# SBUF buffer sharing and double-buffered partial-sum loads in the two-layer graph kernel

A Trainium2 kernel in raw Bass, reviewed for correctness before it was run.

## The reference

~~~python
import numpy as np
import jax
import jax.numpy as jnp
def _softmax(x, axis=-1):
    return jax.nn.softmax(x, axis=axis)
def _gelu(x):
    return jax.nn.gelu(x, approximate=True)
def _silu(x):
    return jax.nn.silu(x)
def _sigmoid(x):
    return jax.nn.sigmoid(x)
def _layernorm(x, axis=-1, eps=1e-05):
    m = jnp.mean(x, axis=axis, keepdims=True)
    v = jnp.var(x, axis=axis, keepdims=True)
    return (x - m) / jnp.sqrt(v + eps)
def _scatter_add(tgt, idx, src, axis=0):
    return tgt.at[idx].add(src)
def _segment_sum(src, seg, n):
    return jax.ops.segment_sum(src, seg, n)
kernel_name = 'mk_adj_resnorm_d2_adj_r2_64f22c'
def setup_inputs(seed: int=0):
    np.random.seed(seed)
    _w = jnp.asarray
    def _rec_inputs():
        import jax
        import jax.numpy as jnp
        _gk = jax.random.key(seed)
        x = -0.0005207 + 1.001 * jax.random.normal(jax.random.fold_in(_gk, 1), (8192, 128), jnp.float32)
        _a = jax.random.bernoulli(jax.random.fold_in(_gk, 2), 0.000488281, (8192, 8192))
        _a = jnp.logical_or(_a, jnp.swapaxes(_a, -1, -2))
        _a = jnp.logical_or(_a, jnp.eye(8192, dtype=bool))
        _af = _a.astype(jnp.float32)
        _af = _af * jax.random.uniform(jax.random.fold_in(_gk, 3), (8192, 8192), jnp.float32, 0.05, 1)
        adj = _af
        return (x, adj)
    x, adj = _rec_inputs()
    def _L0_gnn_setup():
        import jax, jax.numpy as jnp
        import numpy as np
        N, F, OUT = (4096, 128, 128)
        key = jax.random.key(seed)
        k1, k2, k3, k4 = jax.random.split(key, 4)
        features = jax.random.normal(k1, (N, F), dtype=jnp.float32)
        adj = jax.random.uniform(k2, (N, N), dtype=jnp.float32)
        gain = float(np.sqrt(2.0))
        b_n = gain * np.sqrt(6.0 / (F + F))
        neigh_W = jax.random.uniform(k3, (F, F), dtype=jnp.float32, minval=-b_n, maxval=b_n)
        b_l = gain * np.sqrt(6.0 / (2 * F + OUT))
        lin_W = jax.random.uniform(k4, (OUT, 2 * F), dtype=jnp.float32, minval=-b_l, maxval=b_l)
        return {'features': features, 'adj': adj, 'neigh_W': neigh_W, 'lin_W': lin_W}
    _L0_gnn_all = _L0_gnn_setup()
    _L0_gnn_in = {k: v for k, v in _L0_gnn_all.items() if k in ('neigh_W', 'lin_W')}
    del _L0_gnn_all
    def _L1_gnn_setup():
        import jax, jax.numpy as jnp
        import numpy as np
        N_NODES = 8192
        D_FEAT = 128
        key = jax.random.key(seed)
        k1, k2, k3, k4 = jax.random.split(key, 4)
        X = jax.random.normal(k1, (N_NODES, D_FEAT), dtype=jnp.float32)
        A_hat = jax.random.uniform(k2, (N_NODES, N_NODES), dtype=jnp.float32) / N_NODES
        w = jax.random.uniform(k3, (N_NODES,), dtype=jnp.float32)
        W_agg = jax.random.normal(k4, (D_FEAT, D_FEAT), dtype=jnp.float32) / np.sqrt(D_FEAT)
        return {'X': X, 'A_hat': A_hat, 'w': w, 'W_agg': W_agg}
    _L1_gnn_all = _L1_gnn_setup()
    _L1_gnn_in = {k: v for k, v in _L1_gnn_all.items() if k in ('w', 'W_agg')}
    del _L1_gnn_all
    return {'x': x, 'adj': adj, 'L0_gnn_neigh_W': _L0_gnn_in['neigh_W'], 'L0_gnn_lin_W': _L0_gnn_in['lin_W'], 'L1_gnn_w': _L1_gnn_in['w'], 'L1_gnn_W_agg': _L1_gnn_in['W_agg']}
def reference(x, adj, L0_gnn_neigh_W, L0_gnn_lin_W, L1_gnn_w, L1_gnn_W_agg):
    import jax
    import jax.numpy as jnp
    def _L0_gnn_ref(features, adj, neigh_W, lin_W):
        import jax, jax.numpy as jnp
        import numpy as np
        N, F, OUT = (4096, 128, 128)
        h = features @ neigh_W.T
        deg = adj.sum(axis=1, keepdims=True) + 1.0
        h = adj @ h / deg
        z = jnp.concatenate([features, h], axis=-1) @ lin_W.T
        return z
    def _L1_gnn_ref(X, A_hat, w, W_agg):
        import jax, jax.numpy as jnp
        import numpy as np
        N_NODES = 8192
        D_FEAT = 128
        agg = jnp.matmul(jnp.matmul(A_hat, X), W_agg)
        agg = jax.nn.relu(agg)
        s = jax.nn.sigmoid(w)[:, None]
        return s * agg + (1.0 - s) * X
    x = _layernorm(x + _L0_gnn_ref(x, adj, L0_gnn_neigh_W, L0_gnn_lin_W), axis=-1)
    x = _layernorm(x + _L1_gnn_ref(x, adj, L1_gnn_w, L1_gnn_W_agg), axis=-1)
    return x
_drawn_inputs = setup_inputs
def setup_inputs(seed=0):
    import zlib
    import numpy as np
    out = dict(_drawn_inputs(seed))
    spreads = {}
    factors = {}
    for name, (base, spread) in spreads.items():
        noise = np.random.default_rng([zlib.crc32(name.encode()), seed]).standard_normal(out[name].shape)
        drawn = base * np.exp(spread * noise) if base else spread * noise
        out[name] = jnp.asarray(drawn.astype(out[name].dtype))
    for name, factor in factors.items():
        out[name] = (out[name] * factor).astype(out[name].dtype)
    return out
~~~

## The kernel before

This version passed the check below.

~~~python
from contextlib import ExitStack
import concourse.bass as bass
from concourse import mybir
ALU = mybir.AluOpType
ACT = mybir.ActivationFunctionType
F32 = mybir.dt.float32
F32R = mybir.dt.float32r
P = 128
NODES = 8192
FEAT = 128
LAST = FEAT - 1
BLOCK = 512
CHUNKS = NODES // P
BLOCKS = NODES // BLOCK
SUBS = BLOCK // P
TILE_CHUNKS = SUBS
TILES = CHUNKS // TILE_CHUNKS
TILE_COLS = TILE_CHUNKS * BLOCK
RING = 4
LATE_SLOTS = 4
PIECE_CHUNKS = 2
PIECE_COLS = PIECE_CHUNKS * BLOCK
TILE_PIECES = TILE_CHUNKS // PIECE_CHUNKS
HI_BUFS = 4
LO_BUFS = 2
QUARTERS = NODES // TILE_COLS
BANK_CHUNKS = 2
H_FILLS = CHUNKS // BANK_CHUNKS
QUARTER_FILLS = H_FILLS // QUARTERS
H_BANKS = 5
EPS = 1e-5
MOST_SHARED = 8
GROUPS = [(b, b + 1, b) for b in range(MOST_SHARED)] + [(MOST_SHARED, BLOCKS, MOST_SHARED)]
FIRST_SHARING = 1
LOOP_FIRST = MOST_SHARED
ACT_STEPS = {4: "copy sums", 6: "copy partial", 8: "part", 14: "std", 18: "x1 hi"}
PE_TURN = 1
DVE_STEPS = {1: "add partial", 2: "residual", 3: "inverse", 4: "y", 5: "moments", 7: "normalise", 9: "x1 lo"}
PARTIAL_LOAD = 6
def graph_two_layers(nc, adj_tiles, xT, neigh_W, lin_WT, w_nodes, W_agg, partials, out):
    with ExitStack() as ctx:
        def sb(name, shape, dt=F32):
            return ctx.enter_context(nc.sbuf_tensor(name, shape, dt))
        def bank(name):
            return ctx.enter_context(nc.psum_tensor(name, [P, BLOCK], F32))
        def sem(name):
            return ctx.enter_context(nc.semaphore(name))
        ring = sb("ring", [P, RING, TILE_COLS])
        with nc.sbuf_tensor("x_cols", [P, QUARTERS, TILE_COLS], F32) as x_cols:
            pass
        adj_hi = sb("adj_hi", [P, HI_BUFS, PIECE_COLS], F32R)
        adj_lo = sb("adj_lo", [P, LO_BUFS, TILE_COLS], F32R)
        with nc.sbuf_tensor("h_first_half", [P, CHUNKS // 2, 2, FEAT], F32):
            with nc.sbuf_tensor("late_ring", [P, LATE_SLOTS, TILE_COLS], F32) as late_ring:
                pass
        h = sb("h", [P, CHUNKS, 2, FEAT], F32R)
        h_hi, h_lo = h[:, :, 0, :], h[:, :, 1, :]
        x1_hi = sb("x1_hi", [P, CHUNKS, FEAT], F32R)
        x1_lo = sb("x1_lo", [P, CHUNKS, FEAT], F32R)
        neigh_w = sb("neigh_w", [P, FEAT])
        lin_w = sb("lin_w", [P, 2, FEAT])
        agg_w = sb("agg_w", [P, FEAT])
        w_sb = sb("w_sb", [P, CHUNKS])
        ident = sb("ident", [P, FEAT])
        g_raw = sb("g_raw", [P, FEAT])
        first_w = sb("first_w", [P, 2, FEAT])
        gate = sb("gate", [P, CHUNKS])
        keep = sb("keep", [P, CHUNKS])
        sumT = sb("sumT", [P, BLOCK])
        partial_out = sb("partial_out", [P, BLOCK])
        partial_in = sb("partial_in", [P, BLOCK])
        part = sb("part", [P, SUBS, FEAT])
        y = sb("y", [P, SUBS, FEAT])
        eps = sb("eps", [P, 1])
        inv_deg = sb("inv_deg", [P, SUBS])
        deg1 = sb("deg1", [P, SUBS])
        stats = sb("stats", [P, SUBS, 6])
        moments = sb("moments", [P, SUBS, 2])
        std = sb("std", [P, SUBS])
        rstd = sb("rstd", [P, SUBS])
        acc = [bank("acc0"), bank("acc1")]
        acc_partial = bank("acc_partial")
        turned = bank("turned")
        h_ps = [bank(f"h_ps{n}") for n in range(H_BANKS - 2)] + [acc[1], acc_partial]
        turned_v = turned[:, :].rearrange("p (s f) -> p s f", s=SUBS)
        weights_in = sem("weights_in")
        late_in = sem("late_in")
        quarter_in = [sem(f"quarter_in{q}") for q in range(QUARTERS)]
        tile_in = [sem(f"tile_in{r}") for r in range(RING + LATE_SLOTS)]
        gates_in = sem("gates_in")
        partial_stored = sem("partial_stored")
        partial_loaded = sem("partial_loaded")
        out_done = sem("out_done")
        ident_zero = sem("ident_zero")
        ident_made = sem("ident_made")
        ones_made = sem("ones_made")
        eps_made = sem("eps_made")
        g_summed = sem("g_summed")
        g_copied = sem("g_copied")
        g_shifted = sem("g_shifted")
        self_made = sem("self_made")
        gate_made = sem("gate_made")
        keep_made = sem("keep_made")
        h_summed = sem("h_summed")
        h_hi_made = sem("h_hi_made")
        h_lo_made = sem("h_lo_made")
        hi_made = sem("hi_made")
        lo_made = sem("lo_made")
        hi_used = sem("hi_used")
        tile_used = sem("tile_used")
        sum_copied = sem("sum_copied")
        sum_added = sem("sum_added")
        partial_copied = sem("partial_copied")
        turned_made = sem("turned_made")
        part_made = sem("part_made")
        deg_made = sem("deg_made")
        inv_made = sem("inv_made")
        residual_made = sem("residual_made")
        y_made = sem("y_made")
        stats_made = sem("stats_made")
        moments_made = sem("moments_made")
        std_made = sem("std_made")
        rstd_made = sem("rstd_made")
        normed_made = sem("normed_made")
        x1_hi_made = sem("x1_hi_made")
        x1_lo_made = sem("x1_lo_made")
        def all_blocks(engine, step):
            for layer in range(2):
                for first, end, shared in GROUPS:
                    if first < LOOP_FIRST:
                        for b in range(first, end):
                            step(layer, b, shared, b % 2)
                    else:
                        with engine.Fori(0, (end - first) // 2) as pair:
                            step(layer, pair * 2 + first, shared, 0)
                            step(layer, pair * 2 + (first + 1), shared, 1)
        def before(layer, b):
            if isinstance(b, int) and b == 0:
                return None if layer == 0 else (0, BLOCKS - 1)
            return layer, b - 1
        def number(layer, b):
            return b + layer * BLOCKS if layer else b
        def shares(b):
            return not isinstance(b, int) or b >= FIRST_SHARING
        def tile_order(layer, shared):
            return list(range(shared, TILES)) + (list(range(shared)) if layer == 0 else [])
        def tiles_before(layer, b, shared, per=1):
            if layer == 0:
                return b * (TILES // per)
            done = BLOCKS * TILES
            for first, end, s in GROUPS:
                if s == shared:
                    break
                done += (end - first) * (TILES - s)
            return b * ((TILES - shared) // per) + (done - first * (TILES - shared)) // per
        def known_before(layer, b, shared):
            return tiles_before(layer, b if isinstance(b, int) else LOOP_FIRST, shared)
        def buffer_of(layer, b, shared, n, count, per=1):
            return (known_before(layer, b, shared) * per + n) % count
        def slot_of(layer, b, shared, t):
            slots = RING + LATE_SLOTS * layer
            at = known_before(layer, b, shared) + t - layer * BLOCKS * TILES
            slot = at % slots
            memory = ring[:, slot, :] if slot < RING else late_ring[:, slot - RING, :]
            loads = at // slots + 1 + (BLOCKS * TILES // RING if layer and slot < RING else 0)
            if not isinstance(b, int):
                blocks_loads = (TILES if layer == 0 else TILES - shared) // slots
                loads = b * blocks_loads + (loads - LOOP_FIRST * blocks_loads)
            return slot, memory, loads
        block = ctx.enter_context(nc.Block())
        @block.sync
        def _(sp):
            sp.dma_start(neigh_w[:, :], neigh_W).then_inc(weights_in, 16)
            sp.dma_start(lin_w[:, :, :], lin_WT).then_inc(weights_in, 16)
            sp.dma_start(w_sb[:, :], w_nodes).then_inc(gates_in, 16)
            for q in range(QUARTERS):
                sp.dma_start(x_cols[:, q, :], xT[:, q * TILE_COLS:(q + 1) * TILE_COLS]).then_inc(quarter_in[q], 16)
            sp.dma_start(agg_w[:, :], W_agg).then_inc(late_in, 16)
            def load_block(layer, b, shared, parity):
                if layer == 1 and isinstance(b, int) and b == FIRST_SHARING:
                    sp.wait_ge(partial_stored, 16 * (BLOCKS - FIRST_SHARING))
                for t, tile in enumerate(tile_order(layer, shared)):
                    slot, memory, _ = slot_of(layer, b, shared, t)
                    if layer == 1 and isinstance(b, int) and b == 0 and RING <= t < RING + LATE_SLOTS:
                        sp.wait_ge(tile_used, (BLOCKS - 1) * TILES + TILES // 2)
                    elif not (before(layer, b) is None and t < RING):
                        back = RING if layer == 0 or (isinstance(b, int) and b == 0 and t < RING) else RING + LATE_SLOTS
                        sp.wait_ge(lo_made, tiles_before(layer, b, shared) + (t - back + 1))
                    sp.dma_start(memory, adj_tiles[b * TILES + tile, :, :]).then_inc(tile_in[slot], 16)
                    if layer == 1 and shares(b) and t == PARTIAL_LOAD:
                        sp.wait_ge(sum_added, b)
                        sp.dma_start(partial_in[:, :], partials[b - FIRST_SHARING, :, :]).then_inc(partial_loaded, 16)
            all_blocks(sp, load_block)
        @block.gpsimd
        def _(pool):
            nc.gpsimd.memset(ident[:, :], 0.0).then_inc(ident_zero, 1)
            nc.gpsimd.memset(eps[:, :], EPS).then_inc(eps_made, 1)
            nc.gpsimd.memset(h_hi[:, :, LAST:FEAT].bitcast(F32), 1.0)
            nc.gpsimd.memset(h_lo[:, :, LAST:FEAT].bitcast(F32), 0.0).then_inc(ones_made, 1)
            pool.wait_ge(ident_zero, 1)
            nc.gpsimd.affine_select(out=ident[:, :], in_=ident[:, :], compare_op=ALU.not_equal, fill=1.0, base=0,
                                    pattern=[[-1, FEAT]], channel_multiplier=1).then_inc(ident_made, 1)
            with pool.Fori(0, BLOCKS - FIRST_SHARING) as n:
                pool.wait_ge(partial_copied, n + 1)
                pool.dma_start(partials[n, :, :], partial_out[:, :]).then_inc(partial_stored, 16)
            pool.wait_ge(partial_stored, 16 * (BLOCKS - FIRST_SHARING))
            with pool.Fori(0, BLOCKS) as b:
                pool.wait_ge(normed_made, b + (BLOCKS + 1))
                pool.dma_start(out[:, bass.ds(b * SUBS, SUBS), :], y[:, :, :]).then_inc(out_done, 16)
            pool.wait_ge(out_done, 16 * BLOCKS)
        @block.scalar
        def _(act):
            act.wait_ge(gates_in, 16)
            nc.scalar.activation(gate[:, :], w_sb[:, :], ACT.Sigmoid).then_inc(gate_made, 1)
            act.wait_ge(g_summed, 1)
            nc.scalar.copy(g_raw[:, :], turned[:, 0:FEAT]).then_inc(g_copied, 1)
            for c in range(H_FILLS):
                act.wait_ge(h_summed, c + 1)
                src = h_ps[c % H_BANKS][:, :].rearrange("p (c w f) -> p c w f", c=BANK_CHUNKS, w=2)
                chunks = slice(c * BANK_CHUNKS, (c + 1) * BANK_CHUNKS)
                nc.scalar.copy(h_hi[:, chunks, 0:LAST], src[:, :, 0, 0:LAST])
                nc.scalar.copy(x1_hi[:, chunks, :], src[:, :, 1, :]).then_inc(h_hi_made, 1)
            act.wait_ge(eps_made, 1)
            def finish(layer, b, step, tiles_done):
                n = number(layer, b)
                if step == "copy sums" and layer == 0:
                    act.wait_ge(tile_used, tiles_done)
                    if not (isinstance(b, int) and b == 0):
                        act.wait_ge(turned_made, n)
                    nc.scalar.copy(sumT[:, :], acc_of(b)[:, :]).then_inc(sum_copied, 1)
                elif step == "copy partial" and layer == 0 and shares(b):
                    if not (isinstance(b, int) and b == FIRST_SHARING):
                        act.wait_ge(partial_stored, (b - FIRST_SHARING) * 16)
                    nc.scalar.copy(partial_out[:, :], acc_partial[:, :]).then_inc(partial_copied, 1)
                elif step == "part" and layer == 1:
                    act.wait_ge(turned_made, n + 1)
                    for s in range(SUBS):
                        done = nc.scalar.activation(part[:, s, :], turned_v[:, s, :], ACT.Relu,
                                                    scale=gate[:, bass.ds(b * SUBS + s, 1)])
                    done.then_inc(part_made, 1)
                elif step == "std":
                    act.wait_ge(moments_made, n + 1)
                    nc.scalar.activation(std[:, :], moments[:, :, 1], ACT.Sqrt, bias=eps[:, :]).then_inc(std_made, 1)
                elif step == "x1 hi" and layer == 0:
                    act.wait_ge(normed_made, n + 1)
                    nc.scalar.copy(x1_hi[:, bass.ds(b * SUBS, SUBS), :], y[:, :, :]).then_inc(x1_hi_made, 1)
            parity_now = [0]
            def acc_of(b):
                return acc[1 - parity_now[0]]
            def round_block(layer, b, shared, parity):
                parity_now[0] = parity
                tiles_done = tiles_before(layer, b, shared)
                for j in range(len(tile_order(layer, shared)) * TILE_PIECES):
                    t, half = j // TILE_PIECES, j % TILE_PIECES
                    slot, memory, loads = slot_of(layer, b, shared, t)
                    if half == 0:
                        act.wait_ge(tile_in[slot], loads * 16)
                    if before(layer, b) is not None or j >= HI_BUFS:
                        act.wait_ge(hi_used, tiles_done * TILE_PIECES + (j - HI_BUFS + 1))
                        if half == 0:
                            act.wait_ge(lo_made, tiles_done + (t - HI_BUFS // TILE_PIECES + 1))
                    nc.scalar.copy(adj_hi[:, buffer_of(layer, b, shared, j, HI_BUFS, TILE_PIECES), :],
                                   memory[:, half * PIECE_COLS:(half + 1) * PIECE_COLS]).then_inc(hi_made, 1)
                    if before(layer, b) is not None and j in ACT_STEPS:
                        finish(*before(layer, b), ACT_STEPS[j], tiles_done)
            all_blocks(act, round_block)
            for step in ACT_STEPS.values():
                finish(1, BLOCKS - 1, step, None)
        @block.vector
        def _(dve):
            dve.wait_ge(g_copied, 1)
            nc.vector.tensor_scalar(first_w[:, 0, :], g_raw[:, :], g_raw[:, LAST:FEAT], None, ALU.subtract).then_inc(g_shifted, 1)
            dve.wait_ge(ident_made, 1)
            dve.wait_ge(weights_in, 32)
            nc.vector.tensor_tensor(first_w[:, 1, :], lin_w[:, 0, :], ident[:, :], ALU.add).then_inc(self_made, 1)
            for c in range(H_FILLS):
                dve.wait_ge(h_hi_made, c + 1)
                src = h_ps[c % H_BANKS][:, :].rearrange("p (c w f) -> p c w f", c=BANK_CHUNKS, w=2)
                chunks = slice(c * BANK_CHUNKS, (c + 1) * BANK_CHUNKS)
                nc.vector.tensor_tensor(h_lo[:, chunks, 0:LAST], src[:, :, 0, 0:LAST],
                                        h_hi[:, chunks, 0:LAST].bitcast(F32), ALU.subtract)
                nc.vector.tensor_tensor(x1_lo[:, chunks, :], src[:, :, 1, :],
                                        x1_hi[:, chunks, :].bitcast(F32), ALU.subtract).then_inc(h_lo_made, 1)
            dve.wait_ge(gate_made, 1)
            nc.vector.tensor_scalar(keep[:, :], gate[:, :], -1.0, 2.0, ALU.mult, ALU.add).then_inc(keep_made, 1)
            dve.wait_ge(keep_made, 1)
            def finish(layer, b, parity, step, tiles_done):
                n = number(layer, b)
                nodes = bass.ds(b * SUBS, SUBS)
                if step == "add partial" and layer == 1:
                    dve.wait_ge(tile_used, tiles_done)
                    dve.wait_ge(turned_made, n)
                    if shares(b):
                        dve.wait_ge(partial_loaded, (b - FIRST_SHARING + 1) * 16)
                        nc.vector.tensor_tensor(sumT[:, :], acc[parity][:, :], partial_in[:, :], ALU.add).then_inc(sum_added, 1)
                    else:
                        nc.vector.tensor_copy(sumT[:, :], acc[parity][:, :]).then_inc(sum_added, 1)
                elif step == "residual":
                    if layer == 0 and isinstance(b, int) and b == 0:
                        dve.wait_ge(h_lo_made, H_FILLS)
                    if layer == 1 and isinstance(b, int) and b == 0:
                        dve.wait_ge(x1_lo_made, BLOCKS)
                    elif layer == 1:
                        dve.wait_ge(out_done, b * 16)
                    nc.vector.tensor_tensor(y[:, :, :], x1_hi[:, nodes, :].bitcast(F32),
                                            x1_lo[:, nodes, :].bitcast(F32), ALU.add).then_inc(residual_made, 1)
                elif step == "inverse" and layer == 0:
                    dve.wait_ge(turned_made, n + 1)
                    nc.vector.tensor_scalar(deg1[:, :], turned_v[:, :, LAST], 1.0, None, ALU.add).then_inc(deg_made, 1)
                    dve.wait_ge(deg_made, b + 1)
                    nc.vector.reciprocal(inv_deg[:, :], deg1[:, :]).then_inc(inv_made, 1)
                elif step == "y":
                    dve.wait_ge(residual_made, n + 1)
                    if layer == 0:
                        dve.wait_ge(inv_made, b + 1)
                        for s in range(SUBS):
                            done = nc.vector.scalar_tensor_tensor(out=y[:, s, 0:LAST], in0=turned_v[:, s, 0:LAST],
                                                                  scalar=inv_deg[:, s:s + 1], in1=y[:, s, 0:LAST],
                                                                  op0=ALU.mult, op1=ALU.add)
                    else:
                        dve.wait_ge(part_made, b + 1)
                        for s in range(SUBS):
                            done = nc.vector.scalar_tensor_tensor(out=y[:, s, :], in0=y[:, s, :],
                                                                  scalar=keep[:, bass.ds(b * SUBS + s, 1)],
                                                                  in1=part[:, s, :], op0=ALU.mult, op1=ALU.add)
                    done.then_inc(y_made, 1)
                    dve.wait_ge(y_made, n + 1)
                    for s in range(SUBS):
                        done = nc.vector.bn_stats(stats[:, s, :], y[:, s, :])
                    done.then_inc(stats_made, 1)
                elif step == "moments":
                    for s in range(SUBS):
                        done = nc.vector.bn_aggr(moments[:, s, :], stats[:, s, :])
                    done.then_inc(moments_made, 1)
                elif step == "normalise":
                    dve.wait_ge(std_made, n + 1)
                    nc.vector.reciprocal(rstd[:, :], std[:, :]).then_inc(rstd_made, 1)
                    dve.wait_ge(rstd_made, n + 1)
                    for s in range(SUBS):
                        done = nc.vector.tensor_scalar(y[:, s, :], y[:, s, :], moments[:, s, 0:1],
                                                       rstd[:, s:s + 1], ALU.subtract, ALU.mult)
                    done.then_inc(normed_made, 1)
                elif step == "x1 lo" and layer == 0:
                    dve.wait_ge(x1_hi_made, b + 1)
                    nc.vector.tensor_tensor(x1_lo[:, nodes, :], y[:, :, :],
                                            x1_hi[:, nodes, :].bitcast(F32), ALU.subtract).then_inc(x1_lo_made, 1)
            def split_block(layer, b, shared, parity):
                tiles_done = tiles_before(layer, b, shared)
                for t in range(len(tile_order(layer, shared))):
                    hi_at = buffer_of(layer, b, shared, t * TILE_PIECES, HI_BUFS, TILE_PIECES)
                    step = DVE_STEPS.get(t) if before(layer, b) is not None else None
                    dve.wait_ge(hi_made, (tiles_done + (t + 1)) * TILE_PIECES)
                    if before(layer, b) is not None or t >= LO_BUFS:
                        dve.wait_ge(tile_used, tiles_done + (t - LO_BUFS + 1))
                    if step == "moments":
                        dve.wait_ge(stats_made, number(layer, b))
                    nc.vector.tensor_tensor(adj_lo[:, buffer_of(layer, b, shared, t, LO_BUFS), :],
                                            slot_of(layer, b, shared, t)[1],
                                            adj_hi[:, hi_at:hi_at + TILE_PIECES, :].bitcast(F32).rearrange("p a n -> p (a n)"),
                                            ALU.subtract).then_inc(lo_made, 1)
                    if step is not None:
                        finish(*before(layer, b), 1 - parity, step, tiles_done)
            all_blocks(dve, split_block)
            for step in DVE_STEPS.values():
                if step == "moments":
                    dve.wait_ge(stats_made, 2 * BLOCKS)
                finish(1, BLOCKS - 1, 1, step, ALL_TILES)
        @block.tensor
        def _(pe):
            pe.wait_ge(weights_in, 32)
            nc.tensor.matmul(turned[:, 0:FEAT], neigh_w[:, :], lin_w[:, 1, :], start=True, stop=True).then_inc(g_summed, 1)
            pe.wait_ge(g_shifted, 1)
            pe.wait_ge(self_made, 1)
            for c in range(H_FILLS):
                if c % QUARTER_FILLS == 0:
                    pe.wait_ge(quarter_in[c // QUARTER_FILLS], 16)
                if c >= H_BANKS:
                    pe.wait_ge(h_lo_made, c - H_BANKS + 1)
                for s in range(BANK_CHUNKS):
                    at = (c % QUARTER_FILLS) * BANK_CHUNKS * P + s * P
                    done = nc.tensor.matmul(h_ps[c % H_BANKS][:, s * 2 * FEAT:(s + 1) * 2 * FEAT],
                                            x_cols[:, c // QUARTER_FILLS, at:at + P],
                                            first_w[:, :, :].rearrange("p w f -> p (w f)"), start=True, stop=True)
                done.then_inc(h_summed, 1)
            pe.wait_ge(ones_made, 1)
            def finish(layer, b):
                n = number(layer, b)
                if layer == 0:
                    pe.wait_ge(sum_copied, b + 1)
                else:
                    pe.wait_ge(sum_added, b + 1)
                if isinstance(b, int) and b == 0 and layer == 1:
                    pe.wait_ge(late_in, 16)
                if not (isinstance(b, int) and b == 0 and layer == 0):
                    pe.wait_ge(y_made, n)
                for s in range(SUBS):
                    if layer == 0:
                        done = nc.tensor.transpose(turned_v[:, s, :], sumT[:, s * P:(s + 1) * P], ident[:, :])
                    else:
                        done = nc.tensor.matmul(turned_v[:, s, :], sumT[:, s * P:(s + 1) * P], agg_w[:, :],
                                                start=True, stop=True)
                done.then_inc(turned_made, 1)
            def sum_block(layer, b, shared, parity):
                tiles_done = tiles_before(layer, b, shared)
                order = tile_order(layer, shared)
                if not isinstance(b, int) or b >= 2:
                    pe.wait_ge(sum_added if layer else sum_copied, b - 1)
                elif layer == 1:
                    pe.wait_ge(sum_copied, BLOCKS - 1 + b)
                for t, tile in enumerate(order):
                    feats = [(acc[parity], *((x1_hi, x1_lo) if layer else (h_hi, h_lo)), t == 0, t == len(order) - 1)]
                    if layer == 0 and tile < shared:
                        feats.append((acc_partial, x1_hi, x1_lo, tile == 0, tile == shared - 1))
                        if tile == 0 or tile == shared - 1:
                            pe.wait_ge(x1_lo_made, shared if tile == shared - 1 else shared - 1)
                        if tile == 0:
                            if not (isinstance(b, int) and b == FIRST_SHARING):
                                pe.wait_ge(partial_copied, b - FIRST_SHARING)
                    if layer == 1 and isinstance(b, int) and b == 0 and tile in (0, TILES - 1):
                        pe.wait_ge(x1_lo_made, BLOCKS - 1 if tile == 0 else BLOCKS)
                    for half in range(TILE_PIECES):
                        j = t * TILE_PIECES + half
                        hi_buf = buffer_of(layer, b, shared, j, HI_BUFS, TILE_PIECES)
                        chunk = tile * TILE_CHUNKS + half * PIECE_CHUNKS
                        if before(layer, b) is None:
                            pe.wait_ge(h_lo_made, (chunk + PIECE_CHUNKS) // BANK_CHUNKS)
                        pe.wait_ge(hi_made, tiles_done * TILE_PIECES + (j + 1))
                        for bank_, feat_hi, feat_lo, first, _ in feats:
                            for k in range(PIECE_CHUNKS):
                                hi = adj_hi[:, hi_buf, k * BLOCK:(k + 1) * BLOCK]
                                nc.tensor.matmul(bank_[:, :], feat_hi[:, chunk + k, :], hi,
                                                 start=(first and half + k == 0), stop=False)
                                done = nc.tensor.matmul(bank_[:, :], feat_lo[:, chunk + k, :], hi, start=False, stop=False)
                        done.then_inc(hi_used, 1)
                    pe.wait_ge(lo_made, tiles_done + (t + 1))
                    lo_buf = buffer_of(layer, b, shared, t, LO_BUFS)
                    for bank_, feat_hi, _, _, last in feats:
                        for k in range(TILE_CHUNKS):
                            done = nc.tensor.matmul(bank_[:, :], feat_hi[:, tile * TILE_CHUNKS + k, :],
                                                    adj_lo[:, lo_buf, k * BLOCK:(k + 1) * BLOCK], start=False,
                                                    stop=(last and k == TILE_CHUNKS - 1))
                    done.then_inc(tile_used, 1)
                    if t == PE_TURN and before(layer, b) is not None:
                        finish(*before(layer, b))
            all_blocks(pe, sum_block)
            finish(1, BLOCKS - 1)
ALL_TILES = sum((end - first) * (2 * TILES - shared) for first, end, shared in GROUPS)
def kernel(x, adj, L0_gnn_neigh_W, L0_gnn_lin_W, L1_gnn_w, L1_gnn_W_agg):
    import numpy as np
    import concourse.bacc as bacc
    from concourse.bass_utils import run_bass_kernel_spmd
    adj = np.asarray(adj)
    tiles = adj.reshape(BLOCKS, BLOCK, TILES, TILE_CHUNKS, P).transpose(0, 2, 4, 3, 1)
    arrays = {
        "adj_tiles": np.ascontiguousarray(tiles).reshape(BLOCKS * TILES, P, TILE_COLS),
        "xT": np.ascontiguousarray(np.asarray(x).T),
        "neigh_W": np.ascontiguousarray(L0_gnn_neigh_W),
        "lin_WT": np.ascontiguousarray(np.asarray(L0_gnn_lin_W).T.reshape(2, FEAT, FEAT).transpose(1, 0, 2)),
        "w_nodes": np.ascontiguousarray(np.asarray(L1_gnn_w).reshape(CHUNKS, P).T),
        "W_agg": np.ascontiguousarray(L1_gnn_W_agg),
    }
    nc = bacc.Bacc("TRN2", target_bir_lowering=False, num_devices=1)
    args = [nc.dram_tensor(name, a.shape, mybir.dt.from_np(a.dtype), kind="ExternalInput").ap()
            for name, a in arrays.items()]
    partials = nc.dram_tensor("partials", (BLOCKS - FIRST_SHARING, P, BLOCK), F32).ap()
    out = nc.dram_tensor("out", (P, CHUNKS, FEAT), F32, kind="ExternalOutput").ap()
    graph_two_layers(nc, *args, partials, out)
    r = run_bass_kernel_spmd(nc, [arrays], core_ids=[0])
    return np.ascontiguousarray(r.results[0]["out"].transpose(1, 0, 2)).reshape(NODES, FEAT)
~~~

## The change

The change lets the layer-0 partial-sum staging tile and the layer-1 output tile share one buffer, `stage`. The normalise step of layer 1 then no longer ties up `y` until the output DMA has read it. The setup weights `neigh_w`, `lin_w` and `g_raw` move into an overlay on memory that is only needed in layer 1. The space this frees pays for a second `partial_in` slot with its own semaphore, so that a block's stored partial sum can be fetched before the previous block has consumed its own.

~~~diff
--- before.py
+++ after.py
@@ -56,20 +56,22 @@
         h = sb("h", [P, CHUNKS, 2, FEAT], F32R)
         h_hi, h_lo = h[:, :, 0, :], h[:, :, 1, :]
         x1_hi = sb("x1_hi", [P, CHUNKS, FEAT], F32R)
         x1_lo = sb("x1_lo", [P, CHUNKS, FEAT], F32R)
-        neigh_w = sb("neigh_w", [P, FEAT])
-        lin_w = sb("lin_w", [P, 2, FEAT])
         agg_w = sb("agg_w", [P, FEAT])
         w_sb = sb("w_sb", [P, CHUNKS])
         ident = sb("ident", [P, FEAT])
-        g_raw = sb("g_raw", [P, FEAT])
         first_w = sb("first_w", [P, 2, FEAT])
         gate = sb("gate", [P, CHUNKS])
         keep = sb("keep", [P, CHUNKS])
         sumT = sb("sumT", [P, BLOCK])
-        partial_out = sb("partial_out", [P, BLOCK])
-        partial_in = sb("partial_in", [P, BLOCK])
+        stage = sb("stage", [P, SUBS, FEAT])
+        with nc.sbuf_tensor("setup", [P, 4, FEAT], F32) as setup:
+            pass
+        neigh_w = setup[:, 0, :]
+        lin_w = setup[:, 1:3, :]
+        g_raw = setup[:, 3, :]
+        partial_in = sb("partial_in", [P, 2, BLOCK])
         part = sb("part", [P, SUBS, FEAT])
         y = sb("y", [P, SUBS, FEAT])
         eps = sb("eps", [P, 1])
         inv_deg = sb("inv_deg", [P, SUBS])
@@ -81,16 +83,17 @@
         acc = [bank("acc0"), bank("acc1")]
         acc_partial = bank("acc_partial")
         turned = bank("turned")
         h_ps = [bank(f"h_ps{n}") for n in range(H_BANKS - 2)] + [acc[1], acc_partial]
+        stage_flat = stage[:, :, :].rearrange("p s f -> p (s f)")
         turned_v = turned[:, :].rearrange("p (s f) -> p s f", s=SUBS)
         weights_in = sem("weights_in")
         late_in = sem("late_in")
         quarter_in = [sem(f"quarter_in{q}") for q in range(QUARTERS)]
         tile_in = [sem(f"tile_in{r}") for r in range(RING + LATE_SLOTS)]
         gates_in = sem("gates_in")
         partial_stored = sem("partial_stored")
-        partial_loaded = sem("partial_loaded")
+        partial_loaded = [sem(f"partial_loaded{r}") for r in range(2)]
         out_done = sem("out_done")
         ident_zero = sem("ident_zero")
         ident_made = sem("ident_made")
         ones_made = sem("ones_made")
@@ -187,10 +190,11 @@
                         back = RING if layer == 0 or (isinstance(b, int) and b == 0 and t < RING) else RING + LATE_SLOTS
                         sp.wait_ge(lo_made, tiles_before(layer, b, shared) + (t - back + 1))
                     sp.dma_start(memory, adj_tiles[b * TILES + tile, :, :]).then_inc(tile_in[slot], 16)
                     if layer == 1 and shares(b) and t == PARTIAL_LOAD:
-                        sp.wait_ge(sum_added, b)
-                        sp.dma_start(partial_in[:, :], partials[b - FIRST_SHARING, :, :]).then_inc(partial_loaded, 16)
+                        if not isinstance(b, int) or b >= FIRST_SHARING + 2:
+                            sp.wait_ge(sum_added, b - 1)
+                        sp.dma_start(partial_in[:, parity, :], partials[b - FIRST_SHARING, :, :]).then_inc(partial_loaded[parity], 16)
             all_blocks(sp, load_block)
         @block.gpsimd
         def _(pool):
             nc.gpsimd.memset(ident[:, :], 0.0).then_inc(ident_zero, 1)
@@ -201,13 +205,13 @@
             nc.gpsimd.affine_select(out=ident[:, :], in_=ident[:, :], compare_op=ALU.not_equal, fill=1.0, base=0,
                                     pattern=[[-1, FEAT]], channel_multiplier=1).then_inc(ident_made, 1)
             with pool.Fori(0, BLOCKS - FIRST_SHARING) as n:
                 pool.wait_ge(partial_copied, n + 1)
-                pool.dma_start(partials[n, :, :], partial_out[:, :]).then_inc(partial_stored, 16)
+                pool.dma_start(partials[n, :, :], stage_flat).then_inc(partial_stored, 16)
             pool.wait_ge(partial_stored, 16 * (BLOCKS - FIRST_SHARING))
             with pool.Fori(0, BLOCKS) as b:
                 pool.wait_ge(normed_made, b + (BLOCKS + 1))
-                pool.dma_start(out[:, bass.ds(b * SUBS, SUBS), :], y[:, :, :]).then_inc(out_done, 16)
+                pool.dma_start(out[:, bass.ds(b * SUBS, SUBS), :], stage[:, :, :]).then_inc(out_done, 16)
             pool.wait_ge(out_done, 16 * BLOCKS)
         @block.scalar
         def _(act):
             act.wait_ge(gates_in, 16)
@@ -230,9 +234,9 @@
                     nc.scalar.copy(sumT[:, :], acc_of(b)[:, :]).then_inc(sum_copied, 1)
                 elif step == "copy partial" and layer == 0 and shares(b):
                     if not (isinstance(b, int) and b == FIRST_SHARING):
                         act.wait_ge(partial_stored, (b - FIRST_SHARING) * 16)
-                    nc.scalar.copy(partial_out[:, :], acc_partial[:, :]).then_inc(partial_copied, 1)
+                    nc.scalar.copy(stage_flat, acc_partial[:, :]).then_inc(partial_copied, 1)
                 elif step == "part" and layer == 1:
                     act.wait_ge(turned_made, n + 1)
                     for s in range(SUBS):
                         done = nc.scalar.activation(part[:, s, :], turned_v[:, s, :], ACT.Relu,
@@ -290,19 +294,17 @@
                 if step == "add partial" and layer == 1:
                     dve.wait_ge(tile_used, tiles_done)
                     dve.wait_ge(turned_made, n)
                     if shares(b):
-                        dve.wait_ge(partial_loaded, (b - FIRST_SHARING + 1) * 16)
-                        nc.vector.tensor_tensor(sumT[:, :], acc[parity][:, :], partial_in[:, :], ALU.add).then_inc(sum_added, 1)
+                        dve.wait_ge(partial_loaded[parity], (b + parity) * 8)
+                        nc.vector.tensor_tensor(sumT[:, :], acc[parity][:, :], partial_in[:, parity, :], ALU.add).then_inc(sum_added, 1)
                     else:
                         nc.vector.tensor_copy(sumT[:, :], acc[parity][:, :]).then_inc(sum_added, 1)
                 elif step == "residual":
                     if layer == 0 and isinstance(b, int) and b == 0:
                         dve.wait_ge(h_lo_made, H_FILLS)
                     if layer == 1 and isinstance(b, int) and b == 0:
                         dve.wait_ge(x1_lo_made, BLOCKS)
-                    elif layer == 1:
-                        dve.wait_ge(out_done, b * 16)
                     nc.vector.tensor_tensor(y[:, :, :], x1_hi[:, nodes, :].bitcast(F32),
                                             x1_lo[:, nodes, :].bitcast(F32), ALU.add).then_inc(residual_made, 1)
                 elif step == "inverse" and layer == 0:
                     dve.wait_ge(turned_made, n + 1)
@@ -335,10 +337,15 @@
                 elif step == "normalise":
                     dve.wait_ge(std_made, n + 1)
                     nc.vector.reciprocal(rstd[:, :], std[:, :]).then_inc(rstd_made, 1)
                     dve.wait_ge(rstd_made, n + 1)
+                    if layer == 1 and isinstance(b, int) and b == 0:
+                        dve.wait_ge(partial_stored, 16 * (BLOCKS - FIRST_SHARING))
+                    elif layer == 1:
+                        dve.wait_ge(out_done, b * 16)
                     for s in range(SUBS):
-                        done = nc.vector.tensor_scalar(y[:, s, :], y[:, s, :], moments[:, s, 0:1],
+                        to = stage if layer else y
+                        done = nc.vector.tensor_scalar(to[:, s, :], y[:, s, :], moments[:, s, 0:1],
                                                        rstd[:, s:s + 1], ALU.subtract, ALU.mult)
                     done.then_inc(normed_made, 1)
                 elif step == "x1 lo" and layer == 0:
                     dve.wait_ge(x1_hi_made, b + 1)
~~~

## The check

The check is the build for the chip, then a run in the instruction-level simulator with its race detector on. The run must end, and the outputs must be finite and agree with the reference within bounds. The ways it can end:

A. it passes
B. a data race: two accesses to the same memory (SBUF, PSUM or DRAM) that nothing orders, a PSUM bank conflict among them
C. a semaphore race: a wait that different increments can meet, or an increment or clear that is not ordered with a wait and can change what the wait sees
D. deadlock or hang: instructions wait on each other for ever, whether the build finds the cycle, the simulator stops, or the run times out
E. NaN or inf turns up in an output or on the way
F. wrong values: finite, but they differ from the reference by more than the check allows
G. a read of memory that was never written or still holds another tile's data, or an access out of bounds
H. the build refuses the kernel: no space, an operand or instruction that the hardware rules do not allow, or a check of the builder such as low-precision accumulation
I. the chip stops the program with an error

## The review, before the run

**SBUF space.** The old layout spent 2 KiB per partition on `neigh_w`, `lin_w` and `g_raw`, 2 KiB on `partial_out` and 2 KiB on `partial_in`. The new one spends 2 KiB on `stage` and 4 KiB on `partial_in`. The total is unchanged, and the old total was built. The open-and-close allocation of `setup` follows the pattern already used for `x_cols` and `late_ring`.

**`setup` under `partial_in`.** `setup` is 4×128 floats, so it lies under `partial_in[:, 0, :]` only.
- The first write there is the SP load for layer 1, b = 2.
- PE reads `neigh_w` and `lin_w[:, 1, :]`, then raises `g_summed`. ACT writes `g_raw` and raises `g_copied`.
- DVE reads `g_raw` and `lin_w[:, 0, :]`. PE waits for `g_shifted` and `self_made` before the `h_summed` chain that DVE later consumes.
- SP reaches b = 2 only after many waits on `lo_made`, so every use of `setup` is ordered before the load.

**`partial_in` and its two semaphores.** SP loads slot `parity` for b = 1..15.
- Odd b: the load is number (b+1)/2 on its semaphore, so the level is 8(b+1). Even b: it is number b/2, so the level is 8b. `(b + parity) * 8` matches both.
- Checked values are b=1→16, 2→16, 7→64, 8→64, 14→112 and 15→128. The totals are 8 and 7 loads, or 128 and 112.
- DVE passes `1 - parity` for the preceding block. In the rolled loop that gives 1 for `pair*2+7` and 0 for `pair*2+8`, and the tail call passes 1 for block 15.

**Reuse of a slot.** `sp.wait_ge(sum_added, b - 1)` from b = 3 means that blocks 0..b-2 have been added.
- Block b-2 is the last reader of the slot, and `sum_added` is raised by the instruction that reads it.
- That reader had already waited for the full level of its own load. Two loads are therefore never in flight on one semaphore.
- b = 1 and b = 2 each use a fresh slot and need no wait.
- At t = 6, SP has already waited for `lo_made` to within one tile of the end of block b-1. The add for b-2 sits at t = 1 of that block, so the new wait cannot block for ever.
- The shortest layer-1 order has 8 tiles, so t = 6 exists in every block.

**DRAM `partials`.** The wait for 240 at b == 1 still precedes every read.

**`stage`.** This place deserves the least trust, because its writer moves from ACT to DVE between layers.
- Layer 0: ACT writes after `partial_stored` reaches (b-1)*16. The pool DMA reads after `partial_copied`.
- Layer 1, b = 0: DVE waits for `partial_stored` at 240, which is all 15 stores. Each store follows its ACT copy, so all ACT writes and DMA reads are complete.
- Layer 1, later b: `dve.wait_ge(out_done, b * 16)` means output DMAs 0..b-1 have finished. DMA b starts only after `normed_made` for b, so one is in flight at a time.
- Progress: ACT makes the last partial copy at j = 6 of block (1,0). DVE's wait comes at t = 7 of block (1,1). Pool runs its store loop to the end before the output loop, so no cycle arises.

**`y` after the wait is removed from "residual".** In layer 1 no DMA or ACT instruction reads `y` any more, since normalise writes `stage`.
- The remaining hazard is DVE's own read in normalise of b-1 against the residual write of b. At t = 2 DVE has passed `tile_used` at `tiles_done + 1`. That depends on a `lo_made` issued after that normalise, so the two are ordered.
- At the layer boundary the wait for `x1_lo_made` at `BLOCKS` remains. DVE itself waited for `x1_hi_made`, so ACT's last read of `y` is covered.
- Layer 0 still normalises into `y`, as the `x1 hi` and `x1 lo` steps need.

**Other checks.**
- `stage_flat` is [P, 512], which matches `acc_partial` and `partials[n]`.
- Slicing an access pattern again, as in `lin_w[:, 0, :]`, is already done with `h_hi`.
- Every byte of `setup`, `stage` and each `partial_in` slot is written before it is read.
- PSUM use, matmul flags and arithmetic are unchanged.
- One more semaphore still fits in the 256 on the core, of which some are reserved, and the symbolic waits have the same form as before.

Chances: A 93%, B 2.5%, C 1%, D 1%, E 0.3%, F 0.7%, G 0.5%, H 0.9%, I 0.1%.

Forecast: A

## The result

The version failed with a data race.

~~~text
RaceCondition: Single-core race (core 0)
WRITE(y) without proper synchronization with prior op READ(y) which is DVE instruction #1105, but this WRITE is only synchronized with DVE instructions through #1104.
Prior Instruction I-5224 : DVE TensorScalarPtr wait:S[out_done]>=R[DVE_tmp_5221] out=[dt.float32@stage_set:[[512, 128], [1, 128]]] in=[dt.float32@y_set:[[512, 128], [1, 128]], dt.float32@moments_set:[[8, 128], [1, 1]], dt.float32@rstd_set:[[4, 128], [1, 1]]] op0=AluOpType.subtract reverse0=False op1=AluOpType.mult reverse1=False apply_transpose=False is_tensor_scalar_addr=False is_scalar_tensor_tensor=False is_tensor_tensor_scan=False negate_second_output=False 
Current Instruction I-5234 : DVE TensorTensor out=[dt.float32@y_set:[[512, 128], [1, 512]]] in=[dt.float32@x1_hi_set+7680:[[8192, 128], [1, 512]], dt.float32@x1_lo_set+7680:[[8192, 128], [1, 512]]] op=AluOpType.add  update:S[residual_made]++1
~~~

## The repair

A later version passed the same check. Against the failing version:

~~~diff
--- before.py
+++ after.py
@@ -304,6 +304,8 @@
                         dve.wait_ge(h_lo_made, H_FILLS)
                     if layer == 1 and isinstance(b, int) and b == 0:
                         dve.wait_ge(x1_lo_made, BLOCKS)
+                    if not (layer == 0 and isinstance(b, int) and b == 0):
+                        dve.wait_ge(normed_made, n)
                     nc.vector.tensor_tensor(y[:, :, :], x1_hi[:, nodes, :].bitcast(F32),
                                             x1_lo[:, nodes, :].bitcast(F32), ALU.add).then_inc(residual_made, 1)
                 elif step == "inverse" and layer == 0:
~~~

## Why

**The place.** The current instruction reads `x1_hi_set+7680`. One block is `SUBS * FEAT` = 4 × 128 = 512 floats, and 7680 / 512 = 15, so it is the "residual" write of `y` for block 15. The offset is a constant, which fits layer 0's block 15 (finished in layer 1's block 0) as well as layer 1's. The prior instruction writes `stage`, so it is a layer-1 normalise, and layer 0's block 15 is finished before any of those. That leaves layer 1, block 15, in the unrolled tail after the loop, `finish(1, BLOCKS - 1, 1, step, ALL_TILES)`.

The prior instruction reads `y`, `moments` and `rstd`, writes `stage`, and waits on `out_done` against a register. That is the first of the four normalise instructions (s = 0), inside the rolled loop. The last trip has pair = 3 and runs blocks 14 and 15. Each block finishes its predecessor, so the last normalise in the loop belongs to block 14.

**The cause.** The change removed this from "residual":

`elif layer == 1:`
`dve.wait_ge(out_done, b * 16)`

For b = 15 that wait needed 240, so the output DMA of block 14 had to be finished. That DMA waits for `normed_made` at 14 + 17 = 31, which block 14's normalise raises. The old wait therefore protected `y` from two readers: the DMA, and DVE's own normalise. The change moved the DMA's read to `stage`, but normalise still reads `y`.

**Why only the tail.** In every other block a different wait happens to order the two. "residual" runs at t = 2, after `dve.wait_ge(tile_used, tiles_done + (t - LO_BUFS + 1))`. That waits for tile 0 of the current block, whose `lo_made` comes from a DVE instruction issued after the previous block's normalise.

The tail has no splits. In code order block 15 ends like this:
- split of t = 7, raising `lo_made`;
- block 14's reciprocal and its four normalise instructions;
- tail "add partial";
- tail "residual".

The waits in tail "add partial" all lead back to events before that normalise:
- `tile_used` at `ALL_TILES` rests on the `lo_made` of t = 7, issued before it.
- `turned_made` at 31 is block 14's own turn, which its "y" step already needed.
- `partial_loaded[1]` at 128 is the load SP issued at t = 6 of block 15, behind earlier splits.

The last proof DVE holds about itself is `dve.wait_ge(rstd_made, n + 1)`. The reciprocal is the DVE instruction just before the first normalise. This fits "only synchronized with DVE instructions through #1104" against a read at #1105, though the message does not name #1104.

**The repair.** It adds `dve.wait_ge(normed_made, n)` before the residual write. In the tail n = 15 + 16 = 31, which is reached when the last of block 14's four normalise instructions completes. All four reads of `y` are then finished. This is a real ordering on the reader, so it cures the race and does not just quiet the checker.

DVE raises that semaphore earlier in its own program order, so the wait cannot deadlock. The guard skips only layer 0, block 0, which has no predecessor.

By the count above, the wait is needed only in the tail; elsewhere it repeats what `tile_used` gives. A wait placed in the tail alone would probably do (not run). The repair touches nothing else, so the new sharing of `stage`, the `setup` overlay and the two `partial_in` slots stand as they were, and the repaired version passed with them.

The failing run shows one race and does not say whether more would have followed. The passing repair shows that none remained that the check sees.

## On a chip

Nothing shown establishes harm on a chip. The Trainium skill's VectorE page reports stale same-engine reads after a write with no semaphore between them, and says one intervening DVE op removed the effect; here the order is a read followed by a write, which that page does not measure, and by the code the tail's "add partial" stands between the last normalise and the residual write. No semaphore path orders the two, but wrong output from that is not shown.

## The review in hindsight

The review raised the right hazard and closed it too early: "The remaining hazard is DVE's own read in normalise of b-1 against the residual write of b. At t = 2 DVE has passed `tile_used` at `tiles_done + 1`." That holds for blocks run by `split_block`. It was taken to cover every call of "residual" without looking at the call after the loop, `finish(1, BLOCKS - 1, 1, step, ALL_TILES)`, which has no t and no `lo_made` of its own.

The review visited that call only for its parity, "the tail call passes 1 for block 15". It also noted that the shortest layer-1 order has 8 tiles, but did not conclude that `DVE_STEPS` entry 7, "normalise", is then the last thing before the tail. Listing the tail's waits in order (`tile_used` at `ALL_TILES`, `turned_made`, `partial_loaded`) and asking which DVE instruction each proves finished would have shown that all of them predate block 14's normalise.

B was given 2.5% and the forecast was A.

## What to carry to other kernels

When a change removes a wait because one reader of a buffer has moved, list everything else the wait ordered; a wait on a DMA can also be what proves that the engine's own earlier read has finished. Then check each remaining ordering argument at every call site of the step, including the epilogue after a software-pipelined loop, where the loop's incidental waits can be absent. Program order on one engine did not satisfy this check, so under it a DVE instruction that writes over an operand of an earlier DVE instruction without itself reading it, as the residual write does here, needs an explicit drain between the two, or a semaphore path from that earlier instruction or from a later compute instruction on DVE, as `normed_made` on the fourth normalise gives here.
